# A change to a kernel

A Trainium2 kernel in raw Bass. Each change is traced through the code before it is run; then its result is given, and at the end why.

## The inputs

From the reference program:

~~~python
kernel_name = 'mk_lm_tower_d2_tok_ids256_r4_20ade0'
~~~

The reference program's inputs, by name, type and shape:

~~~text
x: int32 [2, 2048]
L0_tok_ple_table: float32 [32000, 512]
L0_attn_ln1_g: float32 [64]
L0_attn_ln1_b: float32 [64]
L0_attn_qkv_w: float32 [64, 192]
L0_attn_qkv_b: float32 [192]
L0_attn_bias_table: float32 [1023]
L0_attn_scale: float32 []
L0_attn_proj_w: float32 [64, 64]
L0_attn_proj_b: float32 [64]
L0_attn_ln2_g: float32 [64]
L0_attn_ln2_b: float32 [64]
L0_ffn_gate_w: float32 [64, 8]
L0_ffn_gate_b: float32 [8]
L0_ffn_w1: float32 [8, 64, 256]
L0_ffn_b1: float32 [8, 256]
L0_ffn_w2: float32 [8, 256, 64]
L0_ffn_b2: float32 [8, 64]
L1_attn_Wq: float32 [64, 64]
L1_attn_Wk: float32 [64, 64]
L1_attn_Wv: float32 [64, 64]
L1_attn_Wo: float32 [64, 64]
L1_ffn_Wq_pk: float32 [64, 512]
L1_ffn_pk_keys: float32 [2, 64, 8, 32]
L1_ffn_Wq: float32 [64, 512]
L1_ffn_keys_table: float32 [32768, 64]
L1_ffn_values_table: float32 [32768, 64]
L1_ffn_Wo: float32 [512, 64]
~~~

## The kernel

This version passes the check below. Parts that the changes do not touch are left out, as marked.

~~~python
from contextlib import ExitStack
import concourse.bass as bass
from concourse import mybir
ALU = mybir.AluOpType
ACT = mybir.ActivationFunctionType
AX = mybir.AxisListType
F32 = mybir.dt.float32
BF16 = mybir.dt.bfloat16
I32 = mybir.dt.int32
U32 = mybir.dt.uint32
U16 = mybir.dt.uint16
P = 128
D = 64
B, N = 2, 2048
TILES = B * N // P
BT = N // P
CH = 512
# ... lines 18 to 23 left out
HEADS, NK, TOPK = 8, 64, 16
RING = 4
REACH = N - P
WIDE = REACH + N
FAR = -1e30
LOWEST = -3.0e38
PAIRS = [(0, 1, 16), (1, 1, 8), (2, 2, 5), (4, 4, 3), (8, 8, 1)]
NC = sum(na * nb for _, na, nb in PAIRS)
FEW = [(0, 0, 8), (8, 16, 4), (12, 24, 2), (14, 29, 2), (16, 34, 1), (17, 37, 1), (18, 40, 1), (19, 43, 1)]
NFEW = 20
def bcast(ap, axis, shape):
    return ap.unsqueeze(axis).to_broadcast(shape)
class Link:
    def __init__(self, eng, sem):
        self.eng, self.sem, self.n = eng, sem, 0
# ... lines 39 to 41 left out
    def mark(self, ins):
        self.n += 1
        ins.then_inc(self.sem, 1)
    def wait(self):
        self.eng.wait_ge(self.sem, self.n)
    def restart(self):
        self.eng.wait_ge(self.sem, self.n)
        self.eng.sem_clear(self.sem)
        self.n = 0
def hold(eng, started, sem, value):
    value = eng.to_reg(value)
    eng.wait_ge(started, 1)
    eng.wait_ge(sem, value)
def build(nc, A, out):
    with ExitStack() as whole:
        def sb(name, shape, dt=F32, ctx=whole):
            return ctx.enter_context(nc.sbuf_tensor(name, shape, dt))
        def ps(name, shape, dt=F32, ctx=whole):
            return ctx.enter_context(nc.psum_tensor(name, shape, dt))
        def sem(name, ctx=whole):
            return ctx.enter_context(nc.semaphore(name))
        h = sb("h", [P, TILES, D])
        xn = sb("xn", [P, TILES, D])
        xT = sb("xT", [P, TILES * P])
        st = sb("st", [P, 4, TILES])
        ident = sb("ident", [P, P])
        ident16 = sb("ident16", [P, P], BF16)
        causal = sb("causal", [P, WIDE], BF16)
        rc = sb("rc", [P, BT])
        s_started = sem("s_started")
        s_tok = [sem(f"s_tok{n}") for n in range(4)]
        s_put = sem("s_put")
        s_dev, s_sq, s_var, s_std, s_norm, s_tr, s_cp, s_nlink, s_vecs = (sem(n) for n in (
            "s_dev", "s_sq", "s_var", "s_std", "s_norm", "s_tr", "s_cp", "s_nlink", "s_vecs"))
        seen = {"chunks": 0, "pairs": 0, "groups": 0}
        s_take = [sem(f"s_take{n}") for n in range(4)]
        s_gathered = [sem(f"s_gathered{n}") for n in range(RING)]
# ... lines 79 to 81 left out
        with ExitStack() as c:
# ... lines 83 to 86 left out
            s_ids, s_rows, s_link, s_iota, s_fill = (sem(n, c) for n in (
# ... lines 88 to 90 left out
            def _(sp):
                sp.dma_start(ids[:, :], A["ids"]).then_inc(s_ids, 16)
            @block.vector
            def _(dve):
                link = Link(dve, s_link)
                dve.wait_ge(s_ids, 16)
                link(nc.vector.tensor_copy(idf[:, :], ids[:, :]))
                link(nc.vector.tensor_scalar(wrap[:, :], idf[:, :], 0.0, float(VOCAB), ALU.is_lt, ALU.mult))
                link(nc.vector.tensor_tensor(idf[:, :], idf[:, :], wrap[:, :], ALU.add))
                link(nc.vector.tensor_scalar(idf[:, :], idf[:, :], 0.0, float(VOCAB - 1), ALU.max, ALU.min))
                nc.vector.tensor_scalar(rows[:, :], idf[:, :], float(PLE // D), float(PLE_START // D),
                                        ALU.mult, ALU.add).then_inc(s_rows, 1)
                dve.wait_ge(s_iota, 1)
                nc.vector.memset(xT[D:P, :], 0.0)
                link(nc.vector.tensor_scalar(rc[:, :], rci[:, :], 1.0, None, ALU.max))
                link(nc.vector.reciprocal(rc[:, :], rc[:, :]))
            @block.gpsimd
            def _(pool):
                nc.gpsimd.iota(rci[:, :], [[P, BT]], base=0, channel_multiplier=1).then_inc(s_iota, 1)
                nc.gpsimd.memset(ident[:, :], 0.0).then_inc(s_fill, 1)
                nc.gpsimd.memset(ident16[:, :], 0.0).then_inc(s_fill, 1)
                nc.gpsimd.memset(causal[:, :], 0.0).then_inc(s_fill, 1)
                pool.wait_ge(s_fill, 3)
                nc.gpsimd.affine_select(out=ident[:, :], in_=ident[:, :], compare_op=ALU.not_equal, fill=1.0,
                                        base=0, pattern=[[-1, P]], channel_multiplier=1)
                nc.gpsimd.affine_select(out=ident16[:, :], in_=ident16[:, :], compare_op=ALU.not_equal, fill=1.0,
                                        base=0, pattern=[[-1, P]], channel_multiplier=1)
                nc.gpsimd.affine_select(out=causal[:, :], in_=causal[:, :], compare_op=ALU.is_ge, fill=FAR,
                                        base=REACH, pattern=[[-1, WIDE]], channel_multiplier=1).then_inc(s_started, 1)
        def biased_attention(c, load, w0, wp, qkb, v_bias, proj_bias, table, scale, dest):
# ... lines 121 to 123 left out
            qs = [sb(f"a0qs{k}", [P, P], F32, c) for k in range(2)]
            prob = [sb(f"a0prob{k}", [P, N], F32, c) for k in range(2)]
            probT = sb("a0probT", [P, N], F32, c)
            biased = sb("a0biased", [P, N], F32, c)
            nmax = [sb(f"a0nmax{k}", [P, 1], F32, c) for k in range(2)]
            rsum = [sb(f"a0rsum{k}", [P, 1], F32, c) for k in range(2)]
# ... lines 130 to 132 left out
            S = ps("a0S", [P, N], F32, c)
# ... lines 134 to 136 left out
            with ExitStack() as cc:
                s_w, s_qk, s_qkc, s_v, s_vc, s_pad = (sem("a0" + n, cc) for n in ("s_w", "s_qk", "s_qkc", "s_v", "s_vc", "s_pad"))
# ... lines 139 to 141 left out
                def _(sp):
                    for dst, src in load:
                        sp.dma_start(dst, src).then_inc(s_w, 16)
                    sp.wait_ge(s_w, 16 * nload)
                @block.tensor
                def _(pe):
                    pe.wait_ge(s_w, 16 * nload)
                    pe.wait_ge(s_pad, 1)
                    for g in range(TILES * P // CH):
                        if g >= 2:
                            pe.wait_ge(s_qkc, 2 * (g - 1))
                        nc.tensor.matmul(tp[g % 2][:, :], w0[:, 0:2 * D], xT[:, g * CH:(g + 1) * CH],
                                         start=True, stop=True).then_inc(s_qk, 1)
                    for g in range(TILES // 8):
                        for k in range(8):
                            last = nc.tensor.matmul(S[:, g * CH + k * D:g * CH + (k + 1) * D],
                                                    xT[:, (8 * g + k) * P:(8 * g + k + 1) * P], w0[:, 2 * D:3 * D],
                                                    start=True, stop=True)
                        last.then_inc(s_v, 1)
                @block.scalar
                def _(act):
                    for g in range(TILES * P // CH):
                        act.wait_ge(s_qk, g + 1)
                        for k, dst in ((0, qT), (1, kT)):
                            nc.scalar.activation(dst[0:D, g * CH:(g + 1) * CH], tp[g % 2][k * D:(k + 1) * D, :],
                                                 ACT.Identity, bias=qkb[:, k:k + 1]).then_inc(s_qkc, 1)
                @block.vector
                def _(dve):
                    nc.vector.memset(w0[D:P, :], 0.0).then_inc(s_pad, 1)
                    for pad in (kT, qs[0], qs[1]):
                        nc.vector.memset(pad[D:P, :], 0.0)
                    for g in range(TILES // 8):
                        dve.wait_ge(s_v, g + 1)
                        nc.vector.tensor_tensor(v[:, 8 * g:8 * g + 8, :], S[:, g * CH:(g + 1) * CH].rearrange("p (k d) -> p k d", d=D),
                                                bcast(v_bias, 1, [P, 8, D]), ALU.add).then_inc(s_vc, 1)
            names = "s_qs s_scores s_read s_max s_prob s_tp s_tpc s_o s_ob s_obt s_obs s_proj s_link s_done"
            (s_qs, s_scores, s_read, s_max, s_prob, s_tp, s_tpc, s_o, s_ob, s_obt, s_obs, s_proj, s_link,
             s_done) = (sem("a0" + n, c) for n in names.split())
# ... lines 180 to 196 left out
            def _(act):
                nc.scalar.preload_act_table(ACT.Exp)
                def stage(j, k):
                    nc.scalar.activation(qs[k][0:D, :], qT[:, bass.ds((2 * j + k) * P, P)], ACT.Copy).then_inc(s_qs, 1)
                def weights(j, k):
                    act.wait_ge(s_max, 2 * j + k + 1)
                    nc.scalar.activation(prob[k][:, :], biased[:, :], ACT.Exp, bias=nmax[k][:, :],
                                         accum_out=rsum[k][:, :]).then_inc(s_prob, 1)
                def turn_over(i):
                    act.wait_ge(s_obt, i + 1)
                    nc.scalar.activation(obT[:, :], OT, ACT.Copy).then_inc(s_obs, 1)
                def item(j, k, first, more):
# ... lines 209 to 213 left out
                    for q in range(NCH):
                        act.wait_ge(s_tp, NCH * i + q + 1)
                        nc.scalar.activation(probT[:, q * CH:(q + 1) * CH], tp[q % 2][:, :], ACT.Copy).then_inc(s_tpc, 1)
# ... lines 217 to 224 left out
            def _(pe):
# ... lines 226 to 233 left out
                def turn_over(i):
                    hold(pe, s_started, s_ob, i + 1)
                    nc.tensor.transpose(OT, ob[:, :], ident[:, :]).then_inc(s_obt, 1)
# ... lines 237 to 296 left out
        def relu_attention(c, w3):
            TG = CH // P
# ... lines 299 to 306 left out
            probT = [sb(f"a1probT{k}", [P, BT, CH], F32, c) for k in range(2)]
# ... lines 308 to 310 left out
            S = ps("a1S", [P, N], F32, c)
            O, OT, PR = (ps("a1" + n, [P, CH], F32, c) for n in ("O", "OT", "PR"))
            (s_w, s_pad, s_fill, s_tri, s_v, s_vc, s_qk, s_qkc, s_scores, s_relu, s_diag, s_o, s_ob, s_obt, s_obs, s_proj,
             s_res) = (sem("a1" + n, c) for n in ("s_w s_pad s_fill s_tri s_v s_vc s_qk s_qkc s_scores s_relu s_diag "
# ... lines 315 to 317 left out
            def _(sp):
                sp.dma_start(w3[0:D, :, :], A["L1_attn_wT"]).then_inc(s_w, 16)
            @block.gpsimd
            def _(pool):
                nc.gpsimd.memset(tri[:, :], 1.0).then_inc(s_fill, 1)
                pool.wait_ge(s_fill, 1)
                nc.gpsimd.affine_select(out=tri[:, :], in_=tri[:, :], compare_op=ALU.is_ge, fill=0.0,
                                        base=0, pattern=[[1, P]], channel_multiplier=-1).then_inc(s_tri, 1)
            @block.tensor
            def _(pe):
# ... lines 328 to 360 left out
                pe.wait_ge(s_w, 16)
# ... lines 362 to 369 left out
                with pe.Fori(0, B) as b:
                    for g in range(NCH):
                        nc.tensor.matmul(S[:, g * CH:(g + 1) * CH], w3[:, 0:2, :].rearrange("c a d -> c (a d)"),
                                         xT[:, bass.ds(b * N + g * CH, CH)], start=True, stop=True).then_inc(s_qk, 1)
# ... lines 374 to 388 left out
            def _(act):
                nc.scalar.preload_act_table(ACT.Relu)
                def turned(b, g):
                    act.wait_ge(s_obt, b * GROUPS + g + 1)
                    nc.scalar.activation(obT[:, :], OT[0:D, :], ACT.Copy).then_inc(s_obs, 1)
                with act.Fori(0, B) as b:
                    for g in range(NCH):
                        act.wait_ge(s_qk, b * NCH + g + 1)
                        for k, to in enumerate((qT, kT)):
                            nc.scalar.activation(to[0:D, g * CH:(g + 1) * CH], S[k * D:(k + 1) * D, g * CH:(g + 1) * CH],
                                                 ACT.Copy).then_inc(s_qkc, 1)
# ... lines 400 to 409 left out
            def _(dve):
# ... lines 411 to 422 left out
                def residual(b, g):
                    dve.wait_ge(s_proj, b * GROUPS + g + 1)
                    at = h[:, bass.ds(b * BT + TG * g, TG), :]
                    nc.vector.tensor_tensor(at, PR[:, 0:TG * D].rearrange("p (u d) -> p u d", d=D), at,
                                            ALU.add).then_inc(s_res, 1)
                with dve.Fori(0, B) as b:
                    for g in range(GROUPS):
                        for r in range(TG):
                            m = TG * g + r
                            src = S[:, r * CH:(r + 1) * CH]
                            dve.wait_ge(s_scores, b * BLOCKS + below(g) + TG * g + m + 1)
                            last = nc.vector.scalar_tensor_tensor(probT[g % 2][:, m, r * P:(r + 1) * P],
                                                                  src[:, r * P:(r + 1) * P], 0.0, tri[:, :], ALU.max, ALU.mult)
                            if r < TG - 1:
                                last = nc.vector.tensor_scalar(probT[g % 2][:, m, (r + 1) * P:], src[:, (r + 1) * P:],
                                                               0.0, None, ALU.max)
                            last.then_inc(s_diag, 1)
                        if g >= 1:
                            divided(b, g - 1)
                        if g >= 2:
                            residual(b, g - 2)
# ... lines 444 to 452 stand in the diff
            chunks0, pairs0, groups0 = seen["chunks"], seen["pairs"], seen["groups"]
            seen["chunks"] += len(affines) * CHUNKS
            seen["pairs"] += CHUNKS // 2
            seen["groups"] += TILES // 4 if transpose else 0
            rounds = [(chunks0 + 2 * (len(affines) * pair + n), n, (2 * pair, 2 * pair + 1))
                      for pair in range(CHUNKS // 2) for n in range(len(affines))]
            def tiles(ch):
                return slice(ch * CHUNK, (ch + 1) * CHUNK)
            if load or beside:
                @block.sync
                def _(sp):
                    for to, frm in load:
                        sp.dma_start(to, frm).then_inc(s_vecs, 16)
                    if beside:
                        beside[0](sp)
            if fetch:
                @block.gpsimd
                def _(pool):
                    fetch(pool)
            @block.vector
            def _(dve):
                link = Link(dve, s_nlink)
                part = [P, CHUNK, D]
                if load:
                    dve.wait_ge(s_vecs, 16 * len(load))
                if beside:
                    beside[1](dve)
                for at, n, chs in rounds:
                    frm = src if n == 0 else xn[:, :, :]
                    for ch in chs:
                        if arrived and n == 0:
                            dve.wait_ge(arrived[ch], 16 * CHUNK)
# ... lines 485 to 492 left out
                    for k, ch in enumerate(chs):
                        dve.wait_ge(s_sq, at + k + 1)
# ... lines 495 to 497 left out
                    for k, ch in enumerate(chs):
                        dve.wait_ge(s_std, at + k + 1)
# ... lines 500 to 511 left out
                    if n == len(affines) - 1:
                        nc.vector.memset(mark[:, :], 0.0).then_inc(s_norm, 1)
# ... lines 514 to 517 left out
            def _(act):
                for at, n, chs in rounds:
                    for k, ch in enumerate(chs):
                        act.wait_ge(s_dev, at + k + 1)
                        nc.scalar.activation(sq[:, tiles(ch), :], xn[:, tiles(ch), :], ACT.Square).then_inc(s_sq, 1)
                    for k, ch in enumerate(chs):
                        act.wait_ge(s_var, at + k + 1)
                        nc.scalar.activation(st[:, 2, tiles(ch)], st[:, 1, tiles(ch)], ACT.Sqrt).then_inc(s_std, 1)
                if transpose:
                    for g in range(TILES // 4):
                        act.wait_ge(s_tr, groups0 + g + 1)
                        nc.scalar.activation(xT[0:D, g * CH:(g + 1) * CH], tp[g % 2][0:D, :], ACT.Copy).then_inc(s_cp, 1)
            if transpose:
                @block.tensor
                def _(pe):
                    for g in range(TILES // 4):
                        pe.wait_ge(s_norm, pairs0 + g // 4 + 1)
                        if g >= 2:
                            pe.wait_ge(s_cp, groups0 + g - 1)
                        for k in range(4):
                            last = nc.tensor.transpose(tp[g % 2][0:D, k * P:(k + 1) * P], xn[:, 4 * g + k, :], ident[:, :])
                        last.then_inc(s_tr, 1)
        with ExitStack() as l0:
# ... lines 541 to 549 left out
            with ExitStack() as c:
                line = sb("line", [P, LX], F32, c)
                s_line, s_long, s_out, s_back, s_fill, s_clear = (sem(n, c) for n in (
# ... lines 553 to 559 left out
                def table_loads(sp):
                    sp.dma_start(line[:, 0:known], row("L0_attn_bias_table")).then_inc(s_line, 16)
                    sp.wait_ge(s_line, 16)
                    part = E * CAP // 2
                    for k in range(2):
                        sp.dma_start(slots_in[k * part:(k + 1) * part, :].rearrange("(p n) d -> p (n d)", p=P - D),
                                     xT[D:P, 0:part * D // (P - D)]).then_inc(s_clear, 16)
                    sp.wait_ge(s_long, 1)
                    sp.dma_start(shear.rearrange("(p n) -> p n", n=LX), line[:, :]).then_inc(s_out, 16)
                    sp.wait_ge(s_out, 16)
                    sp.dma_start(table[:, 0:1024], shear[0:P * (LX - 1)].rearrange("(p n) -> p n", n=LX - 1)[:, P - 1:P - 1 + 1024]
                                 ).then_inc(s_back, 16)
                    sp.wait_ge(s_clear, 32)
# ... lines 573 to 575 left out
                def table_end(dve):
                    dve.wait_ge(s_back, 16)
                    nc.vector.tensor_copy(table[:, 1024:WIDE], table[:, 1023:1024].to_broadcast([P, WIDE - 1024])).then_inc(s_fill, 1)
                norm_block("n0", c, h[:, :, :], [None, (vecs[:, 0, :], vecs[:, 1, :])], load=[
# ... lines 580 to 584 left out
                    beside=(table_loads, lengthen, table_end))
# ... lines 586 to 593 left out
        with ExitStack() as moe:
# ... lines 595 to 621 left out
            with ExitStack() as c:
                pl = ps("pl", [P, TILES * E], F32, c)
                pc = ps("pc", [P, 2, TILES * E], F32, c)
                s_w, s_lg, s_sub, s_exp, s_one, s_cum, s_link, s_tri, s_rank, s_pad = (sem("m" + n, c) for n in (
                    "s_w", "s_lg", "s_sub", "s_exp", "s_one", "s_cum", "s_link", "s_tri", "s_rank", "s_pad"))
                block = c.enter_context(nc.Block())
                loads = [(gw[0:D, :], A["L0_ffn_gate_w"]), (gb[:, :], A["L0_ffn_gate_b"].partition_broadcast(P)),
# ... lines 629 to 633 left out
                def _(sp):
                    for to, frm in loads:
                        sp.dma_start(to, frm).then_inc(s_w, 16)
                    sp.wait_ge(s_w, 16 * len(loads))
                @block.gpsimd
                def _(pool):
                    nc.gpsimd.iota(ranki[:, :], [[-1, E]], base=E, channel_multiplier=0)
                    nc.gpsimd.iota(firsti[:, :], [[CAP, E]], base=-1, channel_multiplier=0)
                    nc.gpsimd.iota(sparei[:, :], [[P, TILES]], base=E * CAP, channel_multiplier=1).then_inc(s_rank, 1)
                    nc.gpsimd.memset(upto[:, :], 1.0).then_inc(s_tri, 1)
                    nc.gpsimd.memset(ones[:, :], 1.0).then_inc(s_tri, 1)
                    pool.wait_ge(s_tri, 2)
                    nc.gpsimd.affine_select(out=upto[:, :], in_=upto[:, :], compare_op=ALU.is_ge, fill=0.0,
                                            base=0, pattern=[[1, P]], channel_multiplier=-1).then_inc(s_tri, 1)
                @block.tensor
                def _(pe):
                    pe.wait_ge(s_w, 16 * len(loads))
                    pe.wait_ge(s_pad, 1)
                    for t in range(TILES):
                        last = nc.tensor.matmul(pl[:, t * E:(t + 1) * E], xT[:, t * P:(t + 1) * P], gw[:, :],
                                                start=True, stop=True)
                    last.then_inc(s_lg, 1)
                    pe.wait_ge(s_tri, 3)
                    pe.wait_ge(s_one, 1)
                    flat = one[:, :, :].rearrange("p t e -> p (t e)")
                    nc.tensor.matmul(pc[:, 0, :], upto[:, :], flat, start=True, stop=True)
                    nc.tensor.matmul(pc[:, 1, :], ones[:, :], flat, start=True, stop=True).then_inc(s_cum, 1)
                @block.scalar
                def _(act):
                    act.wait_ge(s_sub, 1)
                    nc.scalar.activation(pr[:, :, :], lg[:, :, :], ACT.Exp).then_inc(s_exp, 1)
                @block.vector
                def _(dve):
# ... lines 667 to 674 left out
                    dve.wait_ge(s_w, 16 * len(loads))
# ... lines 676 to 690 left out
                    at, step = 0, 1
                    while step < TILES:
# ... lines 693 to 695 left out
                        at, step = 1 - at, 2 * step
# ... lines 697 to 712 left out
            with ExitStack() as c:
# ... lines 714 to 725 left out
                s_pad, s_turned, s_turnc, s_h, s_relu, s_y, s_ye, s_back, s_link = (
                    sem("x" + n, c) for n in "s_pad s_turned s_turnc s_h s_relu s_y s_ye s_back s_link".split())
                s_xe = [sem(f"xs_xe{n}", c) for n in range(2)]
# ... lines 729 to 732 left out
                def _(pool):
                    for t in range(TILES):
                        pool.indirect_dma_start(slots_in, bass.IndirectOffsetOnAxis(ap=put[:, t:t + 1], axis=0),
                                                xn[:, t, :], None).then_inc(s_put, 16)
                    pool.wait_ge(s_back, 16 * E)
                    for t in range(TILES):
                        pool.indirect_dma_start(y[:, t, :], None, slots_out,
                                                bass.IndirectOffsetOnAxis(ap=take[:, t:t + 1], axis=0)).then_inc(s_take[t // CHUNK], 16)
                @block.sync
                def _(sp):
                    sp.wait_ge(s_put, 16 * TILES)
                    for n in range(2):
                        es = slice(n * E // 2, (n + 1) * E // 2)
                        sp.dma_start(xe[:, es, :, :].rearrange("p e k d -> p e (k d)"),
                                     slots_in[es.start * CAP:es.stop * CAP, :].rearrange("(e p k) d -> p e (k d)", p=P, k=RUN)
                                     ).then_inc(s_xe[n], 16)
                    for e in range(E):
                        sp.wait_ge(s_ye, e + 1)
                        sp.dma_start(slots_out[e * CAP:(e + 1) * CAP, :].rearrange("(p k) d -> p (k d)", p=P),
                                     ye[:, e, :, :].rearrange("p k d -> p (k d)")).then_inc(s_back, 16)
                    sp.wait_ge(s_back, 16 * E)
# ... lines 754 to 788 left out
                def _(act):
                    nc.scalar.preload_act_table(ACT.Relu)
                    for g in range(E * RUN // 4):
                        act.wait_ge(s_turned, g + 1)
                        nc.scalar.activation(xeT[0:D, g * CH:(g + 1) * CH], py[g % 2][0:D, :], ACT.Copy).then_inc(s_turnc, 1)
                    for e in range(E):
                        act.wait_ge(s_h, e + 1)
                        for a in range(2):
                            for frm, at, n in zip(part(e % 2, a), (0, CH), (CH, REST)):
                                last = nc.scalar.activation(mid[e % 2][:, a, at:at + n], frm, ACT.Relu,
                                                            bias=b1[:, 2 * e + a:2 * e + a + 1])
                        last.then_inc(s_relu, 1)
                @block.vector
                def _(dve):
# ... lines 803 to 808 left out
                    for n in range(TILES // CHUNK):
                        ts = slice(n * CHUNK, (n + 1) * CHUNK)
# ... lines 811 to 817 left out
                        link.mark(nc.vector.tensor_scalar(fini[:, :], yf, 0.0, 0.0, ALU.mult, ALU.is_equal))
                        link.mark(nc.vector.tensor_tensor(fine[:, :], yf, yf, ALU.is_equal))
                        link(nc.vector.tensor_scalar(yc, yf, -1e4, 1e4, ALU.max, ALU.min))
                        link(nc.vector.tensor_tensor(yc, yc, fine[:, :], ALU.mult))
                        link(nc.vector.copy_predicated(yc, fini[:, :], yf))
                        link(nc.vector.tensor_tensor(hf, hf, yc, ALU.add))
        with ExitStack() as c:
            norm_block("n3", c, h[:, :, :], [None])
        with ExitStack() as c:
# ... lines 827 to 836 stand in the diff
    vals = sb("vals", [P, BT, HEADS, D], F32, c)
    rowbuf = [sb(f"rowbuf{r}", [P, TOPK, W], F32, c) for r in range(RING)]
    prob = [sb(f"prob{k}", [P, N], F32, c) for k in range(2)]
    probT = sb("probT", [P, N], F32, c)
    wq = sb("wq", [D, HEADS * D], F32, c)
    wo = sb("wo", [P, 4, D], F32, c)
    msim = sb("msim", [D, HEADS * 2 * NK], F32, c)
    xs = [sb(f"xs{k}", [D, P], F32, c) for k in range(2)]
    xsim = sb("xsim", [D, P], F32, c)
    qs = [sb(f"qs{k}", [P, P], F32, c) for k in range(2)]
    acc = sb("acc", [P, W], F32, c)
    nmax = sb("nmax", [P, 1], F32, c)
    rsum = sb("rsum", [P, 1], F32, c)
# ... lines 850 to 852 left out
    top = sb("top", [P, HEADS, 2, TOPK], F32, c)
    topi = sb("topi", [P, HEADS, 2, TOPK], U32, c)
    left = sb("left", [P, HEADS, NK], F32, c)
    key0 = sb("key0", [P, HEADS, TOPK], F32, c)
    key1 = sb("key1", [P, HEADS, TOPK], F32, c)
    headrow = sb("headrow", [P, HEADS, TOPK], F32, c)
    headi = sb("headi", [P, HEADS, TOPK], I32, c)
    cand = sb("cand", [P, HEADS, NC], F32, c)
    candi = sb("candi", [P, HEADS, NC], U16, c)
    cleft = sb("cleft", [P, 2, NC], F32, c)
    best = sb("best", [P, HEADS, TOPK], F32, c)
    bestd = sb("bestd", [P, HEADS, TOPK], F32, c)
    beste = sb("beste", [P, HEADS, TOPK], F32, c)
    bests = sb("bests", [P, HEADS], F32, c)
    spot = sb("spot", [P, HEADS, TOPK], U16, c)
    place = sb("place", [P, NC], U16, c)
    placei = sb("placei", [P, NC], I32, c)
    placefew = sb("placefew", [P, NFEW], U16, c)
    candfew = sb("candfew", [P, HEADS, NFEW], U16, c)
    HH = HEADS // 2
    hitfew = sb("hitfew", [P, HH, TOPK // 2, NFEW], U16, c)
# ... lines 874 to 917 stand in the diff
    mix = ps("mix", [P, CH], F32, c)
    Q, KT, O, PR = tp[0][0:D, 0:P], tp[1][0:D, 0:P], mix[:, 0:D], mix[:, P:P + D]
    s_xs, s_xsim, s_sim, s_top, s_q, s_qs, s_acc, s_kt, s_key, s_scores, s_max, s_prob, s_tp, s_tpc, s_o, s_rinv, s_ob = (
        sem("q" + n, c) for n in "s_xs s_xsim s_sim s_top s_q s_qs s_acc s_kt s_key s_scores s_max s_prob s_tp s_tpc s_o s_rinv s_ob".split())
    s_obt, s_obtc, s_pr, s_res, s_out, s_diff, s_wexp, s_row, s_scaled, s_link = (
        sem("q" + n, c) for n in "s_obt s_obtc s_pr s_res s_out s_diff s_wexp s_row s_scaled s_link".split())
    def side(hd):
        return slice(hd % 2 * D, hd % 2 * D + D)
    PIECES = 2
    STEPS, LATE = 3, 3
    EARLY = HEADS - STEPS
    LASTJ = TILES // 2 - 1
    block = c.enter_context(nc.Block())
# ... lines 931 to 939 left out
    def _(pool):
        def tile(j, k, first, more):
            t = 2 * j + k
            for hd in range(HEADS):
                if hd % HH == 0:
                    hold(pool, s_started, s_row, 2 * t + hd // HH + 1)
                hold(pool, s_started, s_acc, t * HEADS + hd + 1 - RING + CREDIT)
                for m in range(TOPK):
                    pool.indirect_dma_start(rowbuf[hd % RING][:, m, :], None, A["memory"],
                                            bass.IndirectOffsetOnAxis(ap=row[k][:, hd, m:m + 1], axis=0)
                                            ).then_inc(s_gathered[hd % RING], 16)
        turns(pool, tile)
    @block.sync
    def _(sp):
        def tile(j, k, first, more):
            t = 2 * j + k
            sp.wait_ge(s_res, t + 1)
            sp.dma_start(out[bass.ds(t, 1), :, :].rearrange("a p d -> p (a d)"),
                         h[:, bass.ds(t, 1), :].rearrange("p a d -> p (a d)")).then_inc(s_out, 16)
        turns(sp, tile)
        sp.wait_ge(s_out, 16 * TILES)
    @block.scalar
    def _(act):
        nc.scalar.preload_act_table(ACT.Exp)
        def stage(t, k):
            nc.scalar.activation(xs[k][:, :], xT[0:D, bass.ds(t * P, P)], ACT.Copy).then_inc(s_xs, 1)
        def stage_ahead(t):
            nc.scalar.activation(xsim[:, :], xT[0:D, bass.ds(t * P, P)], ACT.Copy).then_inc(s_xsim, 1)
# ... lines 968 to 970 left out
        def scale_rows(t, k, hd):
            act.wait_ge(s_gathered[hd % RING], 16 * TOPK * (t * (HEADS // RING) + hd // RING + 1))
# ... lines 973 to 980 left out
        def attend(n, hd):
            for q in range(NCH):
                act.wait_ge(s_tp, NCH * n + q + 1)
                nc.scalar.activation(probT[:, q * CH:(q + 1) * CH], tp[q % 2][:, :], ACT.Copy).then_inc(s_tpc, 1)
            act.wait_ge(s_rinv, n + 1)
            act.wait_ge(s_o, n + 1)
            nc.scalar.activation(ob[:, hd * D:(hd + 1) * D], O, ACT.Copy, scale=rinv[:, :]).then_inc(s_ob, 1)
        def output(t):
            act.wait_ge(s_obt, t + 1)
            nc.scalar.activation(obT[:, :], tp[0][:, :], ACT.Copy).then_inc(s_obtc, 1)
        def tile(j, k, first, more):
            t = 2 * j + k
            tb = j % (BT // 2) * 2 + k
            for hd in range(HEADS):
# ... lines 995 to 1002 left out
                nc.scalar.activation(qs[hd % 2][side(hd), :], Q, ACT.Copy, scale=float(D) ** -0.5).then_inc(s_qs, 1)
                act.wait_ge(s_acc, n + 1 + CREDIT)
                nc.scalar.activation(vals[:, bass.ds(tb, 1), hd, :].rearrange("p a d -> p (a d)"), acc[:, D:W], ACT.Copy)
                act.wait_ge(s_kt, n + 1)
                nc.scalar.activation(keys[side(hd), hd // 2, bass.ds(tb * P, P)], KT, ACT.Copy).then_inc(s_key, 1)
# ... lines 1008 to 1012 left out
                    attend(n - 1, (hd - 1) % HEADS)
                    if hd == 0:
                        output(t - 1)
                if hd == EARLY - 1 and more == 2:
                    stage_ahead(t + 2)
        stage(0, 0)
        stage_ahead(0)
# ... lines 1020 to 1025 stand in the diff
        attend(TILES * HEADS - 1, HEADS - 1)
        output(TILES - 1)
    @block.tensor
    def _(pe):
        def similarities(t, piece, first):
            n = t * PIECES + piece
            if piece == 0:
                pe.wait_ge(s_xsim, t + 1)
            if not first:
                pe.wait_ge(s_top, n)
            nc.tensor.matmul(psim[:, :], xsim[:, :], msim[:, piece * CH:(piece + 1) * CH],
# ... lines 1037 to 1060 left out
        def tile(j, k, first, more):
            t = 2 * j + k
            tb = j % (BT // 2) * 2 + k
            for hd in range(HEADS):
# ... lines 1065 to 1071 left out
                nc.tensor.transpose(KT, acc[:, 0:D], ident[:, :]).then_inc(s_kt, 1)
# ... lines 1073 to 1076 left out
                for q in range(NCH):
                    nc.tensor.matmul(S[:, q * CH:(q + 1) * CH], qs[hd % 2][:, :], keys[:, hd // 2, q * CH:(q + 1) * CH],
                                     start=True, stop=False)
                    last = nc.tensor.matmul(S[:, q * CH:(q + 1) * CH], ident16[:, :],
                                            causal[:, bass.ds(REACH - tb * P + q * CH, CH)], start=False, stop=True)
# ... lines 1082 to 1087 left out
                        output(t - 1)
        for t in range(2):
            for piece in range(PIECES):
                similarities(t, piece, t + piece == 0)
        turns(pe, tile)
        pe.wait_ge(s_prob, TILES * HEADS)
        attend(TILES * HEADS - 1, HEADS - 1)
        output(TILES - 1)
# ... lines 1096 to 1102 stand in the diff
            rows = [(HH * piece + m // 2, m % 2, psim[:, m * NK:(m + 1) * NK], left[:, m, :]) for m in range(HEADS)]
            for hd, p, src, rest in rows:
                link.mark(nc.vector.max(top[:, hd, p, 0:8], src))
            link.wait()
            for hd, p, src, rest in rows:
                link.mark(nc.vector.match_replace(rest, top[:, hd, p, 0:8], src, LOWEST))
            for hd, p, src, rest in rows:
                last = nc.vector.max_index(topi[:, hd, p, 0:8], top[:, hd, p, 0:8], src)
            last.then_inc(s_top, 1)
            link.wait()
            for hd, p, src, rest in rows:
                link.mark(nc.vector.max(top[:, hd, p, 8:16], rest))
            link.wait()
# ... lines 1116 to 1137 stand in the diff
                two = [(pair + m, cleft[:, m, :]) for m in range(2)]
                for hd, rest in two:
                    link.mark(nc.vector.max(best[:, hd, 0:8], cand[:, hd, :]))
                link.wait()
                for hd, rest in two:
                    link.mark(nc.vector.match_replace(rest, best[:, hd, 0:8], cand[:, hd, :], LOWEST))
                    link.mark(nc.vector.max_index(spot[:, hd, 0:8], best[:, hd, 0:8], cand[:, hd, :]))
                link.wait()
                for hd, rest in two:
                    link.mark(nc.vector.max(best[:, hd, 8:16], rest))
                link.wait()
                for hd, rest in two:
                    link.mark(nc.vector.max_index(spot[:, hd, 8:16], best[:, hd, 8:16], rest))
                link.wait()
        def less_largest():
            nc.vector.tensor_tensor(bestd[:, :, :], best[:, :, :], best[:, :, 0:1].to_broadcast([P, HEADS, TOPK]),
                                    ALU.subtract).then_inc(s_diff, 1)
            link.wait()
        def normalise(t, k):
            dve.wait_ge(s_wexp, t + 1)
            link(nc.vector.tensor_reduce(bests[:, :], beste[:, :, :], AX.X, ALU.add))
            link(nc.vector.reciprocal(bests[:, :], bests[:, :]))
            link(nc.vector.tensor_tensor(mixw[k][:, :, :], beste[:, :, :], bcast(bests[:, :], 2, [P, HEADS, TOPK]), ALU.mult))
        def find_rows(t, k, half):
            hs = slice(half * HH, (half + 1) * HH)
            H8 = TOPK // 2
            parts = ((hitfew, 0, NFEW, placefew, candfew), (hit, H8, NC, place, candi))
            for hits, r, n, places, rows in parts:
                link.mark(nc.vector.tensor_tensor(hits[:, :, :, :], bcast(spot[:, hs, r:r + H8], 3, [P, HH, H8, n]),
                                                  places[:, :].unsqueeze(1).unsqueeze(1).to_broadcast([P, HH, H8, n]),
                                                  ALU.is_equal))
            link.wait()
            for hits, r, n, places, rows in parts:
                link.mark(nc.vector.tensor_tensor(hits[:, :, :, :], hits[:, :, :, :], bcast(rows[:, hs, :], 2, [P, HH, H8, n]),
                                                  ALU.mult))
            link.wait()
            for hits, r, n, places, rows in parts:
                last = nc.vector.tensor_reduce(row[k][:, hs, r:r + H8], hits[:, :, :, :], AX.X, ALU.max)
            last.then_inc(s_row, 1)
            dve.wait_ge(s_row, 2 * t + half + 1)
        def begin(t, step):
# ... lines 1179 to 1185 stand in the diff
                choose(range(HH, HEADS))
                less_largest()
            elif step == 1:
                normalise(t, k)
                find_rows(t, k, 0)
            else:
                find_rows(t, k, 1)
        def mix(n, hd):
            dve.wait_ge(s_scaled, n + 1)
            nc.vector.tensor_reduce(acc[:, :], rowbuf[hd % RING][:, :, :].rearrange("p m w -> p w m"), AX.X,
                                    ALU.add).then_inc(s_acc, 1)
        def reciprocal(n):
            dve.wait_ge(s_prob, n + 1)
            nc.vector.reciprocal(rinv[:, :], rsum[:, :]).then_inc(s_rinv, 1)
        def output(t):
            dve.wait_ge(s_pr, t + 1)
            at = h[:, bass.ds(t, 1), :].rearrange("p a d -> p (a d)")
            nc.vector.tensor_tensor(at, PR, at, ALU.add).then_inc(s_res, 1)
        def tile(j, k, first, more):
            t = 2 * j + k
            for hd in range(HEADS):
                n = t * HEADS + hd
                if more or hd < HEADS - 1:
                    mix(n + 1, (hd + 1) % HEADS)
                if hd == 1 and not first:
                    output(t - 1)
                dve.wait_ge(s_scores, n + 1)
                nc.vector.tensor_reduce(nmax[:, :], S[:, :], AX.X, ALU.max, negate=True).then_inc(s_max, 1)
                if hd < LATE and more:
                    finish(t + 1, 1 - k, hd)
                if hd >= EARLY and more == 2:
# ... lines 1217 to 1226 stand in the diff
        link.restart()
        mix(0, 0)
        turns(dve, tile)
        output(TILES - 1)
def kernel(**inputs):
    import numpy as np
    import concourse.bacc as bacc
    from concourse.bass_utils import run_bass_kernel_spmd as run
# ... lines 1235 to 1252 left out
    A = {k: nc.dram_tensor("in_" + k, v.shape, mybir.dt.from_np(v.dtype), kind="ExternalInput").ap()
# ... lines 1254 to 1258 left out
~~~

## The check

Each version is built for the chip and then run in the instruction-level simulator with its race detector on. The run must end, and the outputs must be finite and agree with the reference within bounds. A version can fail by a data race, a semaphore race, a deadlock, NaN or inf, wrong values, a read of memory that it has not written, or a refusal by the build. The simulator fills memory that was never written with NaN and refuses most reads of bytes that still belong to an earlier tile. The race detector takes semaphore waits and drains, with what follows from them, as order. Queue order serves between TensorE's matmuls and transposes, except in the row-tile case below; on another engine it does not order a compute instruction's write after an earlier compute instruction's read, whatever the distance. It also counts as data races, when nothing orders them, two engines on one PSUM bank and 32-partition quadrant, reads included; two matmuls from different row tiles of one tiling mode into one bank and quadrant; and two Pool instructions in which different Q7 cores both read or both write the same 16 partitions, the cores being counted from each operand's start partition. A wait on an engine's compute instruction covers its earlier compute instructions. Most reads of SBUF or PSUM bytes last written under another tensor's name are refused, padding included.

## Change 1, to the kernel above

~~~diff
--- before.py
+++ after.py
@@ -444,9 +444,11 @@
                     divided(b, GROUPS - 1)
                     residual(b, GROUPS - 2)
                     residual(b, GROUPS - 1)
-        def norm_block(name, c, src, affines, add_to=None, load=(), transpose=True, fetch=None, arrived=None, beside=None):
+        def norm_block(name, c, src, affines, add_to=None, load=(), transpose=True, fetch=None, arrived=None,
+                       beside=None, sq=None):
             CHUNK, CHUNKS = 8, TILES // 8
-            sq = sb(name + "sq", [P, TILES, D], F32, c)
+            if sq is None:
+                sq = sb(name + "sq", [P, TILES, D], F32, c)
             tp = [ps(f"{name}tp{k}", [P, CH], F32, c) for k in range(2)]
             mark = sb(name + "mark", [P, 1], F32, c)
             block = c.enter_context(nc.Block())
@@ -827,10 +829,8 @@
             w3 = sb("w3", [P, 4, D], F32, c)
             relu_attention(c, w3)
         with ExitStack() as c:
-            norm_block("n4", c, h[:, :, :], [None])
-        with ExitStack() as c:
-            memory(nc, A, out, c, sb, ps, sem, h, xT, ident, ident16, causal, s_started, s_gathered)
-def memory(nc, A, out, c, sb, ps, sem, h, xT, ident, ident16, causal, s_started, s_gathered):
+            memory(nc, A, out, c, sb, ps, sem, h, xT, ident, ident16, causal, s_started, s_gathered, norm_block)
+def memory(nc, A, out, c, sb, ps, sem, h, xT, ident, ident16, causal, s_started, s_gathered, norm_block):
     W = 2 * D
     CREDIT = RING
     keys = sb("keys", [P, HEADS // 2, N], F32, c)
@@ -874,44 +874,45 @@
     hit = sb("hit", [P, HH, TOPK // 2, NC], U16, c)
     row = [sb(f"row{k}", [P, HEADS, TOPK], U32, c) for k in range(2)]
     mixw = [sb(f"mixw{k}", [P, HEADS, TOPK], F32, c) for k in range(2)]
+    kd = sb("kd", [32, HEADS * 2, NK], F32, c)
+    wd = sb("wd", [32, HEADS * 2, D], F32, c)
     with ExitStack() as cc:
-        kd = sb("kd", [32, HEADS * 2, NK], F32, cc)
-        wd = sb("wd", [32, HEADS * 2, D], F32, cc)
-        pm = ps("pm", [D, HEADS * 2 * NK], F32, cc)
-        s_w, s_m, s_mc, s_zero, s_iota = (sem("p" + n, cc) for n in ("s_w", "s_m", "s_mc", "s_zero", "s_iota"))
-        block = cc.enter_context(nc.Block())
+        s_w, s_m, s_iota, s_fill = (sem("p" + n, c) for n in ("s_w", "s_m", "s_iota", "s_fill"))
         loads = [(kd[:, :, :], A["pk_keysT"]), (wd[:, :, :], A["Wq_pkT"]), (wq[:, :], A["L1_ffn_Wq"]),
                  (wo[:, :, :], A["L1_ffn_Wo"].rearrange("(a p) d -> p a d", p=P))]
-        @block.sync
-        def _(sp):
+        def fill(pool):
+            nc.gpsimd.iota(headi[:, :, :], [[NK * NK, HEADS], [0, TOPK]], base=0, channel_multiplier=0).then_inc(s_iota, 1)
+            nc.gpsimd.iota(placei[:, :], [[1, NC]], base=0, channel_multiplier=0).then_inc(s_iota, 1)
+            for buf in (keys[:, :, :], vals[:, :, :, :], acc[:, :], qs[0][:, :], qs[1][:, :]):
+                nc.gpsimd.memset(buf, 0.0).then_inc(s_fill, 1)
+        def load_all(sp):
             for to, frm in loads:
                 sp.dma_start(to, frm).then_inc(s_w, 16)
+            sp.wait_ge(s_w, 16 * len(loads))
+        def places(dve):
+            dve.wait_ge(s_iota, 2)
+            nc.vector.tensor_copy(headrow[:, :, :], headi[:, :, :])
+            nc.vector.tensor_copy(place[:, :], placei[:, :])
+            for few, at, n in FEW:
+                nc.vector.tensor_copy(placefew[:, few:few + n], placei[:, at:at + n])
+        norm_block("n4", cc, h[:, :, :], [None], fetch=fill, beside=(load_all, places, lambda dve: None),
+                   sq=probT[:, :].rearrange("p (t d) -> p t d", d=D))
+    with ExitStack() as cc:
+        pm = ps("pm", [D, HEADS * 2 * NK], F32, cc)
+        block = cc.enter_context(nc.Block())
         @block.tensor
         def _(pe):
-            pe.wait_ge(s_w, 16 * len(loads))
             for m in range(HEADS * 2):
                 last = nc.tensor.matmul(pm[:, m * NK:(m + 1) * NK], wd[:, m, :], kd[:, m, :], start=True, stop=True)
             last.then_inc(s_m, 1)
         @block.scalar
         def _(act):
             act.wait_ge(s_m, 1)
-            for k in range(2):
-                nc.scalar.activation(msim[:, k * CH:(k + 1) * CH], pm[:, k * CH:(k + 1) * CH], ACT.Copy).then_inc(s_mc, 1)
-        @block.gpsimd
-        def _(pool):
-            nc.gpsimd.iota(headi[:, :, :], [[NK * NK, HEADS], [0, TOPK]], base=0, channel_multiplier=0).then_inc(s_iota, 1)
-            nc.gpsimd.iota(placei[:, :], [[1, NC]], base=0, channel_multiplier=0).then_inc(s_iota, 1)
-            nc.gpsimd.memset(vals[:, :, :, :], 0.0).then_inc(s_zero, 1)
+            nc.scalar.activation(msim[:, 0:CH], pm[:, 0:CH], ACT.Copy)
         @block.vector
         def _(dve):
-            dve.wait_ge(s_iota, 2)
-            nc.vector.tensor_copy(headrow[:, :, :], headi[:, :, :])
-            nc.vector.tensor_copy(place[:, :], placei[:, :])
-            for few, at, n in FEW:
-                nc.vector.tensor_copy(placefew[:, few:few + n], placei[:, at:at + n])
-            nc.vector.memset(keys[:, :, :], 0.0)
-            for k in range(2):
-                nc.vector.memset(qs[k][(1 - k) * D:(2 - k) * D, :], 0.0)
+            dve.wait_ge(s_m, 1)
+            nc.vector.tensor_copy(msim[:, CH:2 * CH], pm[:, CH:2 * CH])
     S = ps("S", [P, N], F32, c)
     tp = [ps(f"tp{k}", [P, CH], F32, c) for k in range(2)]
     psim = ps("psim", [P, CH], F32, c)
@@ -1020,6 +1021,7 @@
         weights(0)
         act.wait_ge(s_sim, PIECES)
         stage_ahead(1)
+        act.wait_ge(s_row, 2)
         scale_rows(0, 0, 0)
         turns(act, tile)
         exponentials(TILES * HEADS - 1, HEADS - 1)
@@ -1096,7 +1098,7 @@
     @block.vector
     def _(dve):
         link = Link(dve, s_link)
-        nc.vector.memset(acc[:, :], 0.0).then_inc(s_acc, CREDIT)
+        nc.vector.memset(rsum[:, :], 0.0).then_inc(s_acc, CREDIT)
         dve.wait_ge(s_acc, CREDIT)
         def halves(t, piece):
             hold(dve, s_started, s_sim, t * PIECES + piece + 1)
@@ -1116,22 +1118,22 @@
             for hd, p, src, rest in rows:
                 link.mark(nc.vector.max_index(topi[:, hd, p, 8:16], top[:, hd, p, 8:16], rest))
             link.wait()
-        def candidates():
-            link.mark(nc.vector.tensor_copy(key0[:, :, :], topi[:, :, 0, :]))
-            link(nc.vector.scalar_tensor_tensor(key1[:, :, :], topi[:, :, 1, :], float(NK), headrow[:, :, :],
+        def candidates(hs):
+            link.mark(nc.vector.tensor_copy(key0[:, hs, :], topi[:, hs, 0, :]))
+            link(nc.vector.scalar_tensor_tensor(key1[:, hs, :], topi[:, hs, 1, :], float(NK), headrow[:, hs, :],
                                                 ALU.mult, ALU.add))
             at = 0
             for a, na, nb in PAIRS:
-                shape = [P, HEADS, na, nb]
-                for to, x, y in ((cand, top[:, :, 0, a:a + na], top[:, :, 1, 0:nb]),
-                                 (candi, key0[:, :, a:a + na], key1[:, :, 0:nb])):
-                    link.mark(nc.vector.tensor_tensor(to[:, :, at:at + na * nb].rearrange("p h (a b) -> p h a b", a=na),
+                shape = [P, hs.stop - hs.start, na, nb]
+                for to, x, y in ((cand, top[:, hs, 0, a:a + na], top[:, hs, 1, 0:nb]),
+                                 (candi, key0[:, hs, a:a + na], key1[:, hs, 0:nb])):
+                    link.mark(nc.vector.tensor_tensor(to[:, hs, at:at + na * nb].rearrange("p h (a b) -> p h a b", a=na),
                                                       x.unsqueeze(3).to_broadcast(shape), y.unsqueeze(2).to_broadcast(shape),
                                                       ALU.add))
                 at += na * nb
             link.wait()
             for few, at, n in FEW:
-                link.mark(nc.vector.tensor_copy(candfew[:, :, few:few + n], candi[:, :, at:at + n]))
+                link.mark(nc.vector.tensor_copy(candfew[:, hs, few:few + n], candi[:, hs, at:at + n]))
             link.wait()
         def choose(heads):
             for pair in range(heads.start, heads.stop, 2):
@@ -1179,7 +1181,7 @@
             if step < PIECES:
                 halves(t, step)
             else:
-                candidates()
+                candidates(slice(0, HEADS))
                 choose(range(0, HH))
         def finish(t, k, step):
             if step == 0:
@@ -1217,10 +1219,14 @@
                     begin(t + 2, hd - EARLY)
                 reciprocal(n)
             link.restart()
-        for step in range(STEPS):
-            begin(0, step)
-        for step in range(LATE):
-            finish(0, 0, step)
+        for half in range(2):
+            halves(0, half)
+            candidates(slice(half * HH, (half + 1) * HH))
+            choose(range(half * HH, (half + 1) * HH))
+            if half == 1:
+                less_largest()
+                normalise(0, 0)
+            find_rows(0, 0, half)
         link.restart()
         for step in range(STEPS):
             begin(1, step)
~~~

### Trace

**Step 1. The hunks in order.**
- `norm_block`: a new parameter `sq`; `n4sq` is allocated only when it is None.
- Call site: the separate n4 context goes, and `memory` receives `norm_block`.
- Setup in `memory`: `kd` and `wd` move to context `c`, and the sems are now `s_w`, `s_m`, `s_iota`, `s_fill`. n4 now runs in this setup with `fetch=fill`, `beside=(load_all, places, lambda)` and `sq` set to a view of `probT`. Pool zeroes `keys`, `vals`, `acc` and both `qs`. A second block does the `pm` matmuls, with ACT and DVE each copying half into `msim`.
- ACT prologue: `act.wait_ge(s_row, 2)` before `scale_rows(0, 0, 0)`.
- DVE start: the credit memset moves from `acc` to `rsum`.
- `candidates(hs)`: sliced by heads; `begin` passes `slice(0, HEADS)`.
- DVE prologue: tile 0 goes half by half, with `find_rows(0, 0, 0)` before `normalise`.

**Step 2. The `sq` view.** TILES = 32 and D = 64, so 32*64 = 2048 = N, and `"p (t d) -> p t d"` fits `probT`. Indexing a rearranged AP is used elsewhere (`shear[...].rearrange(...)[:, P - 1:...]`). ACT writes `sq[:, tiles(ch), :]` with Square and signals `s_sq`, which DVE awaits. `probT` is rewritten in the main block by `attend`, four chunks of 512, under the same tensor name. No stale name is read.

**Step 3. Space.** Does running n4 amid the big buffers overflow SBUF? The old `kd` and `wd` were already live on top of everything in `memory`, 4096 bytes each per partition, and no SBUF tensor is printed after their release. The peak grows only by `n4mark`, 4 bytes plus padding. A sum of the printed buffers gives about 201,800 bytes; with an estimated 4 KiB for lines 850 to 852 it is near 206,000, against about 208 KiB. Lines 79 to 81 are not shown, but the old peak fitted them too. In PSUM n4 has two banks, then `pm` two, then S+tp+psim+mix = 4+2+1+1 = 8. These follow one another because each `cc` closes first.

**Step 4. The n4 block's extra work.** Pool issues two iotas, each incrementing `s_iota`; DVE waits for 2 and then copies `headrow`, `place` and `placefew`. Pool waits for nothing, so no cycle arises. The memsets touch buffers nobody else uses in n4; all start at partition 0, so each core stays on its own partitions. SP issues four loads and waits for 64, the full count, as the Trainium skill's DMA page requires before data counts as landed. `beside[0]` and `beside[1]` are called as printed; the third call lies in left-out lines, and n0's `table_end(dve)` shows its one-argument form, which the lambda matches.

**Step 5. Removed wait: `pe.wait_ge(s_w, ...)` before the `pm` matmuls.** Is PE ordered after the loads of `kd` and `wd`? SP waits for all 64 inside n4's block, and that block closes before the next opens. Whether closing joins the engines is shown by the old code: `s_zero`, on Pool's memset of `vals`, was incremented and never awaited, while ACT wrote `vals` and PE read `vals` in the next block. So block end orders completed work across engines, and SP's wait precedes it. The same covers `wq`, `wo`, the Pool memsets with unawaited `s_fill`, and the new `msim` copies that carry no increment.

**Step 6. The `pm` block.** Sixteen matmuls write columns m*64; eight fill bank 0 and eight bank 1. `s_m` comes with the last, and TensorE matmuls complete in order. ACT then reads columns 0:512 and DVE 512:1024. Do they collide? `pm` is 4096 bytes per partition and PSUM is padded by bank, so the halves are two different banks; the Trainium skill's PSUM page reports different banks clean. The DVE copy has one PSUM input and writes fp32 to SBUF, which is legal.

**Step 7. The credit.** `rsum` memset adds 4 to `s_acc` and DVE waits for 4. ACT's first use of `rsum` is as an accumulator of exponentials, which need `s_max` from DVE, issued after that wait, so the memset is ordered before it. `acc` is written whole by `mix(0, 0)`, behind the block join from Pool's zeroing. Pool's hold for head 0 asks 0+0+1-4+4 = 1, for head 3 asks 4, for head 4 asks 5: unchanged.

**Step 8. DVE prologue, half 0.** `halves(0, 0)` waits for `s_sim` 1 and fills `top` and `topi` for heads HH*0 + m//2 = 0..3. `candidates(slice(0, 4))` reads exactly those heads; shape is [P, 4, na, nb], and the column counts 16+8+10+12+8 = 54 = NC. `choose(range(0, 4))` fills `best` and `spot` for heads 0 to 3. `find_rows(0, 0, 0)` reads `spot`, `candi` and `candfew` for 0:4 and waits for `s_row` 1. Every byte read was written.

**Step 9. Half 1.** PE's `similarities(0, 1)` needs `s_top` 1, given in half 0. `halves` rewrites `left` after its closing `link.wait()`. `candidates(slice(4, 8))` writes disjoint columns; `cleft` is reused after the link wait that closes the preceding pair. `hit` and `hitfew` are rewritten after the wait on `s_row` 1, which covers both reduces. `less_largest` follows `choose` over all eight heads' `best`. `normalise` waits for `s_wexp` 1.

**Step 10. Could the new order starve ACT?** ACT runs stage, `stage_ahead(0)`, `weights(0)` (body not shown; `normalise` shows it must deliver `s_wexp`), waits for `s_sim` 2, `stage_ahead(1)`, then `s_row` 2. DVE needs nothing further from ACT between `s_wexp` and the second `find_rows`, so `s_row` reaches 2. `stage_ahead(1)` precedes that wait, so PE gets `s_xsim` 2 and `begin(1, ...)` can proceed.

**Step 11. `mixw` against early gathers.** Pool may gather heads 0 to 3 after `s_row` 1, before `normalise` writes `mixw[0]`; `s_gathered` alone no longer orders `scale_rows`. The value 2 comes only from `find_rows(0, 0, 1)`, after `normalise`, whose `link` calls wait. Only DVE increments `s_row`, so no other increment can meet it. Pool reading `row[0]` heads 0 to 3 while DVE writes heads 4 to 7 touches different columns.

**Step 12. Into the loop.** `link.restart()` follows the last find, so `begin(1, 2)` rewriting `candi` and `key0` is ordered after all reads. In-loop `finish` is unchanged, and tile 1's `halves` uses `s_sim` 3 and 4 as before.

**Step 13. Weighing.** No fault is found. The riskiest new access is ACT's read of `mixw[0]` for tile 0, closed by `act.wait_ge(s_row, 2)`; next is PE's unguarded read of `kd`, closed by `sp.wait_ge(s_w, 16 * len(loads))` with the block end. The remaining doubt sits in left-out `norm_block` lines. The forecast is a pass.

Verdict before the run: it passes the check (chance of passing: 88 in 100).

### Result

The version passed the check.

## Why change 1 passed

A near version failed with a data race:

~~~text
RaceCondition: Single-core race (core 0)
READ(mixw0) without proper synchronization with prior op WRITE(mixw0) which is DVE instruction #747, but this READ is only synchronized with DVE instructions through #744.
Prior Instruction I-11730 : DVE TensorTensor wait:S[qs_link]>=150 out=[dt.float32@mixw0_set:[[128, 128], [1, 128]]] in=[dt.float32@beste_set:[[128, 128], [1, 128]], dt.float32@bests_set:[[8, 128], [1, 8], [0, 16]]] op=AluOpType.mult  update:S[qs_link]++1
[cut]
~~~

From that version to this one:

~~~diff
--- before.py
+++ after.py
@@ -1022,4 +1022,5 @@
         act.wait_ge(s_sim, PIECES)
         stage_ahead(1)
+        act.wait_ge(s_row, 2)
         scale_rows(0, 0, 0)
         turns(act, tile)
~~~

The place most easily broken is ACT's first `scale_rows(0, 0, 0)`. Its read of `mixw[0]` lies in left-out lines and is inferred from the message and the place of the added wait. In the kernel before the change, tile 0 ran `normalise` before either `find_rows`, in `finish`. Any `s_row` increment that let Pool gather therefore already implied that `mixw[0]` was written, and the wait on `s_gathered` carried that order to ACT.

The change calls `find_rows(0, 0, 0)` first, then `normalise(0, 0)`, then `find_rows(0, 0, 1)`. Pool can now gather heads 0 to 3 at `s_row` 1, before the weights exist, so `s_gathered` proves nothing about them. The added `act.wait_ge(s_row, 2)` restores the order. Only the second `find_rows` brings `s_row` to 2, and it comes after `normalise`.

The near version lacks just that line. Its message names the write as the `TensorTensor` into `mixw0` from `beste` and `bests`, DVE #747, which is the last line of `normalise`. The read is known to be ordered only through #744. That is likely `less_largest`, three vector instructions earlier, whose `s_diff` ACT presumably awaits in unprinted lines. The message's `S[qs_link]>=150` recounts as 64 + 40 + 40 + 4 + 2: halves, candidates, choose, one `find_rows`, two in `normalise`.

The deciding rule, that a semaphore wait or a drain, or what follows from them, must order the read after the write, comes from the check and the message.

The trace in hindsight. Step 11 decided it: it saw that `s_gathered` "no longer orders `scale_rows`" and closed the gap with the wait for 2, exactly what the near version's race confirms. The recounts agree: 201,828 printed bytes, `n4mark` not counted, against "about 201,800", holds of 1, 4 and 5, and 54 candidate columns.

Step 5 inferred the join at block end from how the earlier kernel behaved, and steps 3, 4 and 10 leaned on left-out lines (850 to 852, the third `beside` call, the body of `weights`). The pass settles for the simulator that space suffices, that these calls fit and that the moved loads are ordered. Nothing was run on a chip.

To carry over. When a prologue is reordered so that a producer's signal is sent before a second buffer is written, check each consumer that relied on that signal, even through a DMA's semaphore, to cover the second buffer as well.
